# A change to a kernel

A Trainium2 kernel in raw Bass. Each change is traced through the code before it is run; then its result is given, and at the end why.

## The inputs

The reference program's inputs, by name, type and shape:

~~~text
x: float32 [12500, 32]
src: int32 [200000]
dst: int32 [200000]
edge_attr3_2x32: float32 [200000, 2, 32]
edge_attr_4: float32 [200000, 4]
edge_attr_8: float32 [200000, 8]
L0_gnn_W1: float32 [32, 32]
L0_gnn_b1: float32 [32]
L0_gnn_W2s: float32 [32, 64]
L0_gnn_b2s: float32 [64]
L0_gnn_W2d: float32 [32, 64]
L0_gnn_b2d: float32 [64]
L0_gnn_attn: float32 [1, 2, 32]
L2_gnn_W1: float32 [8, 64]
L2_gnn_b1: float32 [64]
L2_gnn_W2: float32 [64, 64]
L2_gnn_b2: float32 [64]
L2_gnn_W3: float32 [64, 256]
L2_gnn_b3: float32 [256]
L2_gnn_Ws: float32 [8, 8]
L2_gnn_Wv: float32 [8, 8]
L3_gnn_w: float32 [4, 32, 32]
L3_gnn_fc_w: float32 [1, 64]
L3_gnn_fc_b: float32 [1]
L3_gnn_bias: float32 [32]
~~~

## The kernel

This version passes the check below. Parts that the changes do not touch are left out, as marked.

~~~python
import concourse.bass as bass
from concourse import mybir
from contextlib import ExitStack
F32 = mybir.dt.float32
I32 = mybir.dt.int32
BF16 = mybir.dt.bfloat16
ALU = mybir.AluOpType
ACT = mybir.ActivationFunctionType
AX = mybir.AxisListType
NODES, REAL_EDGES, FEAT = 12500, 200000, 32
EP = 128
EDGES = EP * 1568
COLS = EDGES // EP
CH = 16
# ... lines 15 to 19 left out
NP = 128
# ... lines 21 to 23 left out
GR = 4
# ... lines 25 to 31 left out
class Chain:
# ... lines 33 to 37 left out
    def mark(self, ins):
        self.link(ins)
        return self.n
    def until(self, n):
        self.eng.wait_ge(self.sem, n)
# ... lines 43 to 52 left out
class Kernel:
# ... lines 54 to 66 left out
    def own(self, name):
        self.owned += 1
        return self.stack.enter_context(self.nc.semaphore(f"{name}_{self.owned}"))
# ... lines 70 to 90 left out
    def wait(self, eng, who, *needs):
        ticking = False
        values = [value if isinstance(value, int) else eng.to_reg(value) for value in needs[1::2]]
        for sem, value in zip(needs[0::2], values):
            if isinstance(value, int):
                if value > 0:
                    eng.wait_ge(sem, value)
            else:
                eng.wait_ge(sem, value)
                ticking = True
        if ticking:
            eng.sem_inc(self.sem("tick_" + who), 1)
# ... lines 103 to 114 left out
def cols(t):
    return bass.ds(t * CH, CH)
def cols2(i):
    return bass.ds(i * (2 * CH), 2 * CH)
def build(nc, A, out):
    top = ExitStack()
    with top:
        K = Kernel(nc, top)
# ... lines 123 to 126 left out
        def sb(stack, name, shape, dt=F32):
            return stack.enter_context(nc.sbuf_tensor(once(name), shape, dt))
        def ps(stack, name, shape, dt=F32):
            return stack.enter_context(nc.psum_tensor(once(name), shape, dt))
# ... lines 131 to 137 left out
        before = sb(top, "before", [128, 128])
# ... lines 139 to 183 left out
        with ExitStack() as st:
# ... lines 185 to 188 left out
            chain_v, chain_p = K.sem("chain_v"), K.sem("chain_p")
# ... lines 190 to 230 left out
        class EdgeMasks:
# ... lines 232 to 237 left out
            def scratch(self, st, ends=None, rows=None, key=None):
# ... lines 239 to 248 left out
                self.rows = ps(st, "rows", [128, 2, 512]) if rows is None else rows
# ... lines 250 to 299 left out
        def node_stage(begin, finish, n_out=FEAT, operand=None, weights=None, gather=None, normal=None, then=None, stores=None, place=None, exps=None, mend=None):
# ... lines 301 to 306 left out
            with ExitStack() as st:
# ... lines 308 to 315 left out
                for n, (_, _, outs) in enumerate(products):
                    spread_w.append(None if wide else sb(st, f"spread_w{n}", [128, 4 * outs]))
                    turned_ps.append(ps(st, f"turned_ps{n}", [128, most, 128]))
                    turned.append(sb(st, f"turned{n}", [128, most, 128]))
                    prod.append(ps(st, f"prod{n}", [NP, -(-SET * outs // 512) * 512]))
# ... lines 321 to 326 left out
                if mend is not None:
# ... lines 328 to 332 left out
                    turn = ps(st, "turn", [FEAT, EP])
                    back = ps(st, "back", [EP, FEAT])
                    rest = [ps(st, f"rest{g}", [NP, SET, FEAT]) for g in range(2)]
                    tails_in, tails_turned, carried, carries_back, carries_spread, rest_made = (K.sem(n) for n in (
                        "tails_in", "tails_turned", "carried", "carries_back", "carries_spread", "rest_made"))
                spread_in, zeroed, begun, varied, rooted, renewed, done, stored, chain_v = (K.sem(n) for n in (
                    "spread_in", "zeroed", "begun", "varied", "rooted", "renewed", "done", "stored0", "chain_v"))
# ... lines 340 to 377 left out
                def _(pe):
# ... lines 379 to 386 left out
                    for g, at in enumerate(sets):
# ... lines 388 to 393 left out
                        for n, (source, w, outs) in enumerate(products):
# ... lines 395 to 398 left out
                            for q, (b, m) in enumerate(pieces):
                                piece = source[:, at.start + b, :] if wide else source[:, at.start + b:at.start + b + m, :].rearrange("p b f -> p (b f)")
                                last = nc.tensor.transpose(turned_ps[n][0:128 if wide else m * FEAT, q, :], piece, ident[:, :])
                            last.then_inc(n_turned[n], 1)
# ... lines 403 to 405 left out
                            for q, (b, m) in enumerate(pieces):
                                k = 128 if wide else m * FEAT
                                last = nc.tensor.matmul(prod[n][:, b * outs:(b + m) * outs], turned[n][0:k, q, :],
                                                        w if wide else spread_w[n][0:k, 0:m * outs], start=True, stop=True)
                            last.then_inc(n_prod[n], 1)
                @block.scalar
                def _(act):
# ... lines 413 to 416 left out
                    def copy(n, g):
                        act.wait_ge(n_turned[n], g + 1)
                        if g:
                            act.wait_ge(n_prod[n], g)
                        pieces = pieces_of(sets[g])
                        full = [q for q, (b, m) in enumerate(pieces) if wide or m == 4]
                        if len(full) < len(pieces):
                            part = pieces[-1][1] * FEAT
                            nc.scalar.copy(turned[n][0:part, len(full), :], turned_ps[n][0:part, len(full), :])
                        nc.scalar.copy(turned[n][:, 0:len(full), :], turned_ps[n][:, 0:len(full), :]).then_inc(n_copied[n], 1)
                    for g in range(SETS):
# ... lines 428 to 431 left out
                        if weights is not None:
                            copy(0, g)
                        if normal == "after":
                            root(g)
                        if then:
                            copy(1, g)
                @block.vector
                def _(dve):
                    c = Chain(dve, chain_v)
# ... lines 441 to 503 left out
        class ListSums:
            def __init__(self, st, width, tables, beside):
                self.width, self.tables, self.beside = width, [edge_rows(table) for table in tables], beside
                held = ps(st, "fresh", [EP, -(-width * (CH + 1) // 512) * 512])
# ... lines 508 to 526 left out
            def store(self, act, t, k, i):
                K.wait(act, "act", self.scanned, t + 1, self.stored[k], i * 16)
                nc.scalar.copy(self.rows[:, k, :, self.width:], self.beside[k]).then_inc(self.tops_copied, 1)
                nc.scalar.copy(self.rows[:, k, :, 0:self.width], self.run[k][:, :, 1:CH + 1].rearrange("p f c -> p c f")).then_inc(self.copied, 1)
                K.wait(act, "act", self.copied, t + 1)
                act.dma_start(self.tables[k][:, cols(i), :], self.rows[:, k, :, :]).then_inc(self.stored[k], 16)
# ... lines 533 to 535 left out
        class RowSums:
            def __init__(self, st, table, buffers=1):
                self.table, self.buffers = edge_rows(table), buffers
                fresh = [ps(st, f"fresh{k}", [EP, FEAT, CH]) for k in range(buffers)]
# ... lines 540 to 548 left out
            def start(self):
                for k in range(2):
                    last = nc.vector.memset(self.keep[k][:, :, 0], 0.0)
                return [last, nc.vector.memset(self.run[1][:, :, CH - 1], 0.0)]
            def mask(self, act, t, k):
                K.wait(act, "act", self.scanned, t - 1)
                flags = by_dst.cont[:, bass.ds(t * CH + 1, CH - 1)].unsqueeze(1).to_broadcast([EP, FEAT, CH - 1])
                nc.scalar.copy(self.keep[k][:, :, 1:CH], flags).then_inc(self.kept, 1)
            def carry(self, c, t, k):
                return c.mark(nc.vector.tensor_tensor(self.so_far[:, :], self.run[1 - k][:, :, CH - 1],
                                                      by_dst.cont[:, bass.ds(t * CH, 1)].to_broadcast([EP, FEAT]), ALU.mult))
            def begin(self, c, k):
                return c.mark(nc.vector.tensor_tensor(self.fresh[k][:, :, 0], self.fresh[k][:, :, 0], self.so_far[:, :], ALU.add))
# ... lines 562 to 568 left out
            def store(self, act, t, k, i):
# ... lines 570 to 573 left out
                nc.scalar.copy(self.rows[:, k * CH:(k + 1) * CH, :], self.run[k][:, :, :].rearrange("p f c -> p c f")).then_inc(self.copied, 1)
# ... lines 575 to 579 left out
        class Spread:
            def __init__(self, st, width, table, masks, psum=False, init=None):
# ... lines 582 to 585 left out
                if psum:
                    held = ps(st, "sheld", [EP, -(-width * (CH + 1) // 512) * 512])
# ... lines 588 to 595 left out
                self.laid, self.spread = K.sem("spread_laid"), K.sem("spread_done")
# ... lines 597 to 605 left out
            def start(self):
                for k in range(2):
                    last = nc.vector.memset(self.keep[k][:, :, 0], 0.0)
                first = self.fresh[0][:, :, 0] if self.psum else self.run[1][:, :, CH]
                return [last, nc.vector.tensor_copy(first, self.init[:, :])]
            def load(self, eng, who, p):
                K.wait(eng, who, self.laid, 2 * p)
                eng.dma_start(self.raw[:, :, :], self.table[:, cols2(p), :]).then_inc(self.raw_in, 16)
            def lay(self, act, t, k, i):
                K.wait(act, "act", self.spread, t - 1)
                flags = self.masks.cont[:, cols(t)].unsqueeze(1).to_broadcast([EP, self.width, CH])
                nc.scalar.copy(self.keep[k][:, :, 1:CH + 1], flags)
# ... lines 618 to 621 left out
                nc.scalar.copy(self.fresh[k][:, :, 1:CH + 1], self.raw[:, k * CH:(k + 1) * CH, :].rearrange("p c f -> p f c")).then_inc(self.laid, 1)
            def scan(self, dve, c, t, k):
                if not self.psum:
                    c.step(nc.vector.tensor_copy(self.fresh[k][:, :, 0], self.run[1 - k][:, :, CH]))
                K.wait(dve, "dve", self.laid, t + 1)
# ... lines 627 to 632 left out
        class SegmentSoftmax:
            def __init__(self, st, e, n_heads, floor):
# ... lines 635 to 645 left out
                self.turn = ps(st, "turn", [n_heads, 2, 512])
                self.back = ps(st, "back", [EP, 2, 512])
# ... lines 648 to 711 left out
        class Starts:
            def __init__(self, st, banks, lists):
                self.counts, self.block_tot, self.start_of, self.end_f = (sb(st, name, [NP, NB]) for name in (
                    "counts", "block_tot", "start_of", "end_f"))
                self.cnt_ps = [ps(banks, f"cnt_ps{n}", [NP, 512])[:, 0:NB] for n in range(lists)]
                sum_ps = ps(banks, "sum_ps", [NP, 512])
# ... lines 718 to 726 left out
            def prefix(self, dve, c, n, first, last, has, base, edges):
# ... lines 728 to 737 left out
                c.link(nc.vector.tensor_copy(last[:, :], end_f[:, :]))
# ... lines 739 to 749 left out
        class Ranks:
            def __init__(self, st, which, chunks, iota, then=None, after=None):
# ... lines 752 to 762 left out
                turn_bank = ps(st, "turn_bank", [NP, 512])
                self.turn_ps = turn_bank[:, 0:GR * 64].bitcast(BF16).rearrange("p (g e) -> p g e", g=GR)
                self.place_ps = turn_bank[:, 384:384 + NB]
                self.own_ps = ps(st, "own_ps", [EP, GR, EP])
                self.cross_ps = ps(st, "cross_ps", [EP, 2, 512])
                self.rank_ps = [ps(st, f"rank_ps{k}", [EP, GR, NB]) for k in range(2)]
# ... lines 769 to 776 left out
            def turn(self, pe, n, k, q):
                K.wait(pe, "pe", self.turned_sb, n, self.place_out, n)
                for g in range(GR):
                    last = nc.tensor.transpose(self.turn_ps[:, g, 0:EP], self.hot_lo[k][:, q * GR + g, :], identb[0:EP, 0:EP])
                last.then_inc(self.turned, 1)
            def rank(self, pe, n, k, q):
                s = q % 2
                K.wait(pe, "pe", self.selected, GR * (n - 1), self.copied_same, n + 1)
                for b in range(GR):
# ... lines 786 to 790 left out
                    last = nc.tensor.matmul(o, self.own_same[s][:, b, :], self.hot_hi[k][:, q * GR + b, :], start=False, stop=True)
                last.then_inc(self.ranked, 1)
# ... lines 793 to 796 left out
            def group(self, pe, r, k, q, last_chunk):
# ... lines 798 to 810 left out
                for a in range(GR - 1):
                    bank, at = self.cross(a, a + 1)
                    later = hot_tb[:, a + 1:GR, :].rearrange("p c e -> p (c e)")
                    last = nc.tensor.matmul(self.cross_ps[:, bank, at:at + (GR - 1 - a) * EP], hot_tb[:, a, :], later, start=True, stop=True)
                last.then_inc(self.samed, 1)
# ... lines 816 to 820 left out
                for g in range(GR):
                    last = nc.tensor.matmul(self.place_ps, self.hot_lo[k][:, q * GR + g, :], self.hot_hi[k][:, q * GR + g, :],
                                            start=False, stop=g == GR - 1)
                last.then_inc(self.placed, 1)
# ... lines 825 to 830 left out
            def take_turned(self, act, n, q):
                K.wait(act, "act", self.turned, n + 1, self.ranked, n - (GROUPS - 1))
                nc.scalar.copy(self.hot_tb[q][:, :, :], self.turn_ps[:, :, 0:EP])
                nc.scalar.copy(self.hot_t[q][:, :, :], self.turn_ps[:, :, 0:EP]).then_inc(self.turned_sb, 1)
            def begin_act(self, act):
                nc.scalar.copy(self.place_sb[0][:, :], base_src[self.which][:, :]).then_inc(self.place_out, 1)
                self.take_turned(act, 0, 0)
            def count_on(self, act, r, k, q, last_chunk):
# ... lines 839 to 843 left out
                nc.scalar.copy(self.cross_same[s][:, :, :], self.cross_ps[:, :, 0:3 * EP]).then_inc(self.copied_same, 1)
                K.wait(act, "act", self.placed, n + 1, self.ranked, n - (GROUPS - 2))
                turning = self.after is not None and n + 1 == self.after * GROUPS
                nc.scalar.copy(self.place_sb[(q + 1) % GROUPS][:, :], base_src[self.then][:, :] if turning else self.place_ps).then_inc(self.place_out, 1)
# ... lines 848 to 850 left out
            def compare(self, lo, hi, t, k, done):
                nc.vector.tensor_tensor(self.hot_lo[k][:, :, :], self.iota[:, 0:128].unsqueeze(1).to_broadcast([EP, CH, 128]),
                                        lo[:, cols(t)].unsqueeze(2).to_broadcast([EP, CH, 128]), ALU.is_equal)
                nc.vector.tensor_tensor(self.hot_hi[k][:, :, :], self.iota[:, 0:NB].unsqueeze(1).to_broadcast([EP, CH, NB]),
                                        hi[:, cols(t)].unsqueeze(2).to_broadcast([EP, CH, NB]), ALU.is_equal).then_inc(done, 1)
# ... lines 856 to 866 left out
        w_agg = sb(top, "w1", [FEAT, FEAT])
        b_agg = sb(top, "b1", [NP, FEAT])
# ... lines 869 to 884 left out
        with ExitStack() as st:
            w, bias = w_first, b_first
            f_s = sb(st, "f_s", [NP, NB, 64])
            def project(c, at, product):
                for half, f in enumerate((f_s, f_d)):
                    side = slice(64 * half, 64 * half + 64)
                    c.link(nc.vector.tensor_tensor(f[:, at, :], product[:, :, side], bias[:, side].unsqueeze(1).to_broadcast([NP, blocks(at), 64]), ALU.add))
# ... lines 892 to 896 left out
        with ExitStack() as st:
# ... lines 898 to 900 left out
            with ExitStack() as time:
# ... lines 902 to 904 left out
                iota_ps = ps(time, "iota_ps", [EP, 512])
                with ExitStack() as banks:
                    N = Starts(time, banks, 2)
                    edge_ps = ps(banks, "edge_ps", [128, 2, 512])
                by_dst.scratch(time, dst_ends, edge_ps, alpha[:, 0, :])
                R = Ranks(time, PTRS, chunks_of(PTRS, 0, PAIRS), iota_ps)
            with ExitStack() as time:
                en_back = [sb(time, f"en_back{s}", [EP, 2 * CH, 64]) for s in range(2)]
                zw = ps(time, "zw", [EP, CH, 64])
                fifth = sb(time, "fifth", [EP, CH, 64])
                r_ps = ps(time, "r_ps", [EP, CH, 64])
                y_top = ps(time, "y_top", [EP, 512])[:, 0:CH * HEADS0].rearrange("p (c h) -> p c h", h=HEADS0)
# ... lines 917 to 920 left out
            gathered = [K.own(f"gathered{k}") for k in range(2)]
# ... lines 922 to 924 left out
            cleared, added, tilted, scored, hots, counted, chain_v, loaded, posed_ahead, brought, multiplied, lowered, base_kept = (
                K.sem(n) for n in ("cleared", "added", "tilted", "scored", "hots", "counted", "chain_v", "loaded", "posed_ahead",
# ... lines 927 to 933 left out
            def _(sp):
                sp.dma_start(attn[:, :], on_all(A["L0_gnn_attn"].rearrange("a h f -> (a h f)"), EP)).then_inc(loaded, 16)
                by_dst.load(sp)
                def body(p, s):
                    K.wait(sp, "sp", gathered[s], p * (BOTH // 2) + (BOTH // 2 if s else BOTH), stored, 16 * p)
# ... lines 939 to 942 left out
            def _(pool):
                def body(p, s):
                    K.wait(pool, "pool", stored, 16 * (p - 1))
                    for g in range(2 * CH):
                        if g % 8 == 0:
                            keep_step(p, g // 4)
                        pool.indirect_dma_start(en[s][:, g, :], None, tab_s0,
                                                bass.IndirectOffsetOnAxis(ap=src_i[:, p * 2 * CH + g:p * 2 * CH + g + 1], axis=0)).then_inc(gathered[s], 16)
# ... lines 951 to 969 left out
            def _(act):
# ... lines 971 to 977 left out
                def lay_rows(t, i, s, k):
                    K.wait(act, "act", rows_in, max(2 * 16, 16 * i + 16) if isinstance(i, int) else 16 * i + 16, multiplied, t)
                    nc.scalar.copy(r_ps[:, :, :], r_in[s][:, k * CH:(k + 1) * CH, :]).then_inc(brought, 1)
# ... lines 981 to 997 left out
                nc.scalar.copy(base_src[PTRS][:, :], R.place_sb[0][:, :]).then_inc(base_kept, 1)
# ... lines 999 to 1032 left out
            def _(pe):
                by_dst.turn(pe)
                def count(n, t, k):
                    K.wait(pe, "pe", hots, t + 1)
                    for g in range(CH):
                        last = nc.tensor.matmul(N.cnt_ps[n], R.hot_lo[k][:, g, :], R.hot_hi[k][:, g, :], start=False, stop=False)
                    last.then_inc(counted, 1)
# ... lines 1040 to 1057 left out
            def _(dve):
                c = Chain(dve, chain_v)
# ... lines 1060 to 1086 left out
                def keep(r, k):
                    c.link(nc.vector.tensor_copy(ends_ahead[:, cols(r)], dst_i[:, cols(R.chunk(r))]))
                    K.wait(dve, "dve", R.selected, (r + 1) * CH)
                    c.step(nc.vector.tensor_copy(pos_ahead[:, cols(r)], R.pos[k][:, :]))
# ... lines 1091 to 1112 left out
                def body(i, s):
                    for k in range(2):
# ... lines 1115 to 1120 left out
                        K.wait(dve, "dve", brought, t + 1)
# ... lines 1122 to 1125 left out
                        topped = c.mark(nc.vector.tensor_reduce(y_top, y_heads, AX.X, ALU.max))
                        K.wait(dve, "dve", tilted, t + 1)
                        sloped = c.mark(nc.vector.tensor_tensor(zw[:, :, :], zw[:, :, :], fifth[:, :, :], ALU.max))
                        c.until(topped)
                        nc.vector.tensor_tensor(y_heads, y_heads, y_top.unsqueeze(3).to_broadcast([EP, CH, HEADS0, FEAT]), ALU.subtract).then_inc(lowered, 1)
                        c.until(sloped)
                        weighted = c.mark(nc.vector.tensor_tensor(zw[:, :, :], zw[:, :, :], attn[:, :].unsqueeze(1).to_broadcast([EP, CH, 64]), ALU.mult))
                        c.until(weighted)
                        nc.vector.tensor_reduce(alpha[:, :, cols(t)].rearrange("p h c -> p c h"),
# ... lines 1135 to 1142 left out
        with ExitStack() as st:
            y_in = [sb(st, f"y{s}", [EP, 2 * CH, 64]) for s in range(2)]
            ZS = 4
            z = [sb(st, f"z{n}", [EP, CH, 64]) for n in range(ZS)]
            total = sb(st, "total", [EP, CH, HEADS0])
            small_ps = ps(st, "small_ps", [EP, 512])
# ... lines 1149 to 1152 left out
            S = RowSums(st, sums, buffers=2)
# ... lines 1154 to 1157 left out
            weighted, exped, divided, added, chain_v = (
                K.sem(n) for n in ("weighted", "exped", "divided", "heads_added", "chain_v"))
# ... lines 1160 to 1172 left out
            def _(pool):
                to_send = (AHEAD - SENT) * CH
                sent_by = lambda t: SENT * CH + t * to_send // (2 * PAIRS)
                def weigh(t, p, s, k):
# ... lines 1177 to 1179 left out
                    at = alpha[:, :, cols(t)].rearrange("p h c -> p c h").unsqueeze(3).to_broadcast([EP, CH, HEADS0, FEAT])
# ... lines 1181 to 1189 left out
            def _(pe):
                def add_heads(t, k):
                    K.wait(pe, "pe", divided, t + 1, S.scanned, t - 1)
                    for n in range(HEADS0):
                        last = nc.tensor.matmul(S.message(k), ident[0:EP, 0:EP], z[t % ZS][:, :, n * FEAT:(n + 1) * FEAT].rearrange("p c f -> p f c"),
                                                start=n == 0, stop=first_chunk(t) and n == HEADS0 - 1)
                    if not first_chunk(t):
                        K.wait(pe, "pe", brought_on, t)
                        last = nc.tensor.matmul(S.message(k)[:, :, 0], ident[0:EP, 0:EP], so_far[k][:, :], start=False, stop=True)
                    last.then_inc(added, 1)
# ... lines 1200 to 1226 left out
            def _(dve):
                c = Chain(dve, chain_v)
# ... lines 1229 to 1274 left out
        with ExitStack() as st:
            w, bias = w_agg, b_agg
            def begin(c, at):
                c.link(nc.vector.tensor_tensor(x[:, at, :], x[:, at, :], bias[:, :].unsqueeze(1).to_broadcast([NP, blocks(at), FEAT]), ALU.add))
# ... lines 1279 to 1283 left out
        def gather_rows(st):
            rows = [sb(st, f"hs{k}", [EP, CH, FEAT]) for k in range(2)]
            gathered = [K.own(f"gathered{k}") for k in range(2)]
            def gather(pool, t, k, keep_step):
                for g in range(CH):
                    if g and g % 4 == 0:
                        keep_step(g // 4)
                    pool.indirect_dma_start(rows[k][:, g, :], None, tab_h,
                                            bass.IndirectOffsetOnAxis(ap=src_i[:, t * CH + g:t * CH + g + 1], axis=0)).then_inc(gathered[k], 16)
            return rows, gathered, gather
        MUL, HID, TPW = 8, 64, 256
        weights = ExitStack()
        w1 = sb(weights, "w1_pairs", [128, CH // 2, 128])
        w2 = sb(weights, "w2_pair", [128, 128])
        w3 = sb(weights, "w3_pair", [128, 2, MUL, 4, MUL])
        b1 = sb(weights, "b1_pair", [128, 1])
        b2 = sb(weights, "b2_pair", [128, 1])
# ... lines 1301 to 1305 left out
        with ExitStack() as st:
            rows, gathered, gather = gather_rows(st)
            S = RowSums(st, sums)
            iota_ps = ps(st, "iota_ps", [EP, 512])[:, 0:128]
            with ExitStack() as banks:
                N = Starts(st, banks, 1)
            LATE_CHUNKS = PAIRS - AHEAD
            R = Ranks(st, PTRS, chunks_of(PTRS, AHEAD, PAIRS) + chunks_of(ROWS, 0, PAIRS), iota_ps, then=ROWS, after=LATE_CHUNKS)
# ... lines 1314 to 1318 left out
            b3_turned = sb(st, "b3_turned", [1, MUL, 4, MUL])
# ... lines 1320 to 1327 left out
            laid, chain_v = K.sem("laid"), K.sem("chain_v")
            block = st.enter_context(nc.Block())
            small = [(w1[n * MUL:(n + 1) * MUL, n // 2, (n % 2) * HID:(n % 2 + 1) * HID], A["L2_gnn_W1"]) for n in range(CH)]
            for o in range(2):
                at = slice(o * HID, (o + 1) * HID)
                small += [(w2[at, at], A["L2_gnn_W2"]), (w3_in[at, o, :], A["L2_gnn_W3"]),
                          (b1[at, :], A["L2_gnn_b1"].unsqueeze(1)), (b2[at, :], A["L2_gnn_b2"].unsqueeze(1))]
            small += [(w3h[:, :, :], A["L3_gnn_w"].rearrange("h f o -> f h o")),
                      (fc[:, :, :].rearrange("p s o -> p (s o)"), on_all(A["L3_gnn_fc_w"][0, :], FEAT)),
                      (fcb[:, :], on_all(A["L3_gnn_fc_b"])), (own_w[0:MUL, 0:MUL], A["L2_gnn_Ws"])]
            for u in range(MUL):
                for m in range(3):
                    at = MUL + 3 * u + m
                    small.append((own_w[at:at + 1, MUL + m:FEAT:3], A["L2_gnn_Wv"][u:u + 1, :]))
# ... lines 1342 to 1358 left out
            def _(pe):
                def count(t, k):
                    K.wait(pe, "pe", hots, t + 1)
                    for g in range(CH):
                        last = nc.tensor.matmul(N.cnt_ps[0], R.hot_lo[k][:, g, :], R.hot_hi[k][:, g, :], start=False, stop=False)
                    last.then_inc(counted, 1)
# ... lines 1365 to 1374 left out
            def _(pool):
                for t in range(2 * PAIRS):
# ... lines 1377 to 1381 left out
                    K.wait(pool, "pool", laid, t - 1)
                    gather(pool, t, t % 2, keep_step)
            @block.scalar
            def _(act):
                for t in range(2 * PAIRS):
# ... lines 1387 to 1394 left out
                    K.wait(act, "act", gathered[k], p * (16 * CH) + 16 * CH, S.scanned, t)
                    nc.scalar.copy(S.message(k), rows[k][:, :, :].rearrange("p c f -> p f c")).then_inc(laid, 1)
# ... lines 1397 to 1399 left out
            def _(dve):
                c = Chain(dve, chain_v)
                for ins in S.start():
                    c.link(ins)
                for w in (w1[:, :, :], w2[:, :], w3_in[:, :, :], own_w[:, :]):
# ... lines 1405 to 1407 left out
                for n in range(4):
                    c.link(nc.vector.tensor_scalar(b3_turned[:, :, n, :], b3[:, n * 64:(n + 1) * 64].rearrange("p (u w) -> p w u", w=MUL),
# ... lines 1410 to 1419 left out
                for n in range(4):
                    c.link(nc.vector.tensor_scalar(w3[:, :, :, n, :], w3_in[:, :, n * 64:(n + 1) * 64].rearrange("p o (u w) -> p o w u", w=MUL),
# ... lines 1422 to 1426 left out
                c.link(nc.vector.tensor_copy(iota_ps, iota_row[0:EP, :]))
                c.link(nc.vector.tensor_scalar(a_src[:, :, HEADS3], node_of[:, :], 1.0, None, ALU.add))
                c.restart()
                R.start()
                def keep(r, k):
                    K.wait(dve, "dve", R.selected, (r + 1) * CH)
                    kept = pos_late[:, cols(r)] if r < LATE_CHUNKS else pos_even[:, cols(r - LATE_CHUNKS)]
                    c.step(nc.vector.tensor_copy(kept, R.pos[k][:, :]))
                def add_up(t, k):
                    S.carry(c, t, k)
                    K.wait(dve, "dve", laid, t + 1)
                    c.join()
                    c.until(S.begin(c, k))
                    S.scan(dve, t, k)
                    c.restart()
                def count(n):
                    K.wait(dve, "dve", counted, n - 1)
                    R.compare(lo_s, hi_s, 2 * n + ROWS, n % 2, hots)
                def ranks(r, k):
                    if r:
                        for q in range(2, GROUPS):
                            R.pick(dve, r * GROUPS - GROUPS + q, 1 - k, q)
                        keep(r - 1, 1 - k)
                    if r < RANKED - 1:
                        R.hot(dve, r + 1, 1 - k)
                    for q in range(2):
                        R.pick(dve, r * GROUPS + q, k, q)
                for t in range(MID):
                    for n in counts_at[t]:
                        count(n)
                    add_up(t, t % 2)
                dve.wait_ge(counted, PAIRS + 1)
                N.prefix(dve, c, 0, first_src[ROWS], last_src[ROWS], has_src[ROWS], base_src[ROWS], HALF)
                R.hot(dve, 0, 0)
                for t in range(MID, 2 * PAIRS):
                    r = t - MID
                    if r < RANKED:
                        ranks(r, r % 2)
                    elif r == RANKED:
                        for q in range(2, GROUPS):
                            R.pick(dve, (RANKED - 1) * GROUPS + q, (RANKED - 1) % 2, q)
                        keep(RANKED - 1, (RANKED - 1) % 2)
                    add_up(t, t % 2)
        K.recycle()
        def begin(c, at):
            c.step(nc.vector.tensor_tensor(agg[:, at, :], agg[:, at, :], of_set(has_dst[:, at]), ALU.mult))
            c.link(nc.vector.tensor_tensor(x[:, at, :], x[:, at, :], agg[:, at, :], ALU.add))
        node_stage(begin, None, gather=[(sums, last_dst, agg)], mend=sums, normal="after", stores=table_of_h)
        with ExitStack() as st:
            rows, gathered, gather = gather_rows(st)
            S = RowSums(st, sums)
            radial_t = [sb(st, f"radial_t{s}", [128, 2, EP]) for s in range(2)]
            sh = sb(st, "sh", [EP, COLS, 4])
            x1 = sb(st, "x1", [128, 2, 4 * EP])
            x2 = [sb(st, f"x2_{k}", [128, 2, 4 * EP]) for k in range(2)]
            hv1 = sb(st, "hv1", [EP, CH, MUL, 3])
            zz = [sb(st, f"zz{k}", [EP, CH, 3, MUL]) for k in range(2)]
            zv = [sb(st, f"zv{k}", [EP, CH, 3, MUL]) for k in range(2)]
# ... lines 1485 to 1499 stand in the diff
            w3_cols = w3[:, :, :, :, :].rearrange("p o w n u -> p (o w n u)")
            b3_cols = b3_rows[:, :, :].rearrange("p o n -> p (o n)")
            @block.sync
            def _(sp):
                def body(i, s):
                    K.wait(sp, "sp", hid, layer1_at(2 * i - 3, 1) + 1)
                    sp.dma_start(radial_t[s][:, :, :], A["edge_attr_8"][2 * i:2 * i + 2, :, :].rearrange("k q p -> q k p")).then_inc(radial_in[s], 16)
                    if i == 1:
                        sp.dma_start(sh[:, :, :], edge_rows(A["edge_attr_4"])).then_inc(sh_in, 16)
                turns(body)
            @block.gpsimd
            def _(pool):
                for t in range(2 * PAIRS):
                    K.wait(pool, "pool", copied_hs, t - 1, prepared, t - 1)
                    gather(pool, t, t % 2, lambda quarter: K.wait(pool, "pool", tpw, 4 * (t - 2) + quarter))
            @block.tensor
# ... lines 1516 to 1529 stand in the diff
                        K.wait(pe, "pe", acted, layer2_at(t, a) + 1, taken, 4 * t + q - 1)
                    else:
                        K.wait(pe, "pe", taken, 4 * t + q - 1)
                    for j in range(2):
                        b = (q % 2) * 2 + j
                        o = tp_ps[q % 2][:, j, :]
                        nc.tensor.matmul(o, x2[k][:, a, b * EP:(b + 1) * EP], w3_cols, start=True, stop=False)
                        last = nc.tensor.matmul(o, ones_b[:, :], b3_cols, start=False, stop=True)
                    last.then_inc(tpw, 1)
                for a in range(2):
                    hidden1(0, a)
                for a in range(2):
                    hidden2(0, a)
                for a in range(2):
                    hidden1(1, a)
                def body(i):
                    for k in range(2):
                        t = 2 * i + k
                        for q in range(4):
                            products(t, k, q)
                            if q < 2 and t + 1 < 2 * PAIRS:
                                hidden2(t + 1, q)
                            if q >= 2 and t + 2 < 2 * PAIRS:
                                hidden1(t + 2, q - 2)
                pairs(body)
            @block.scalar
            def _(act):
                def layer1(t):
# ... lines 1558 to 1578 stand in the diff
                    for k in range(2):
                        t = 2 * i + k
                        more = t + 1 < 2 * PAIRS
# ... lines 1582 to 1587 stand in the diff
                            S.store(act, t - 1, 1 - k, i - 1 + k)
                        if more:
                            copy_hs(t + 1, 1 - k, i + k)
                        if t + 2 < 2 * PAIRS:
                            layer1(t + 2)
                pairs(body)
                lay(2 * PAIRS - 1, 1)
                S.store(act, 2 * PAIRS - 1, 1, PAIRS - 1)
                S.finish(act)
            @block.vector
            def _(dve):
                chains = [Chain(dve, chain_v), Chain(dve, chain_odd)]
                for ins in S.start():
# ... lines 1601 to 1619 stand in the diff
                        t = 2 * i + k
                        c, last_c = chains[k], chains[1 - k]
                        more = not known_ge(t, 2 * PAIRS - 1)
                        def total(q, done):
                            c.until(done)
                            K.wait(dve, "dve", taken, 4 * t + q + 1)
                            four = slice(4 * q, 4 * q + 4)
                            a, b = prod_a[q % 2], prod_b[q % 2]
                            c.link(nc.vector.tensor_reduce(msg[k][:, four, 0:MUL], a[:, :, :, 0:2 * MUL], AX.X, ALU.add))
                            c.link(nc.vector.tensor_reduce(res_p[:, four, :], a[:, :, :, 2 * MUL:3 * MUL], AX.X, ALU.add))
                            return c.mark(nc.vector.tensor_reduce(res_q[:, four, :].rearrange("p c n -> p (c n)"),
                                                                  b[:, :, :, :].rearrange("p n i u -> p (n i) u"), AX.X, ALU.add))
                        made, summed = {}, {}
                        K.wait(dve, "dve", prepared, t + 1, copied_hs, t + 1)
                        last_c.join()
                        for q in range(4):
                            K.wait(dve, "dve", tpw, 4 * t + q + 1)
                            four = slice(4 * q, 4 * q + 4)
                            wts = tp_ps[q % 2][:, :, :].rearrange("p j (o w n) -> p (j o) w n", o=2, w=MUL)
                            if q >= 2:
                                c.until(summed[q - 2])
                            made[q] = c.mark(nc.vector.tensor_tensor(
                                prod_a[q % 2][:, :, :, :], wts[:, :, :, 0:3 * MUL],
                                zz[k][:, four, :, :].rearrange("p c n u -> p c (n u)").unsqueeze(2).to_broadcast([EP, 4, MUL, 3 * MUL]), ALU.mult))
                            nc.vector.tensor_tensor(
                                prod_b[q % 2][:, :, :, :],
                                wts[:, :, :, 3 * MUL:].rearrange("p c w u -> p (c w) u").unsqueeze(2).to_broadcast([EP, 4 * MUL, 3, MUL]),
                                zv[k][:, four, :, :].rearrange("p c i u -> p c (i u)").unsqueeze(2).to_broadcast([EP, 4, MUL, 3 * MUL]),
                                ALU.mult).then_inc(taken, 1)
                            if q == 1:
                                last_c.restart()
                                if not first_chunk(t):
                                    K.wait(dve, "dve", laid, t)
                                    c.until(S.begin(c, 1 - k))
                                    S.scan(dve, t - 1, 1 - k, settle=False)
                            if q == 0:
                                K.wait(dve, "dve", laid, t - 1)
                            else:
                                summed[q - 1] = total(q - 1, made[q - 1])
                        summed[3] = total(3, made[3])
                        c.until(summed[3])
                        crossed = c.mark(nc.vector.tensor_tensor(cross[:, :, :, :], res_p[:, :, :].unsqueeze(3).to_broadcast([EP, CH, MUL, 3]), sh1(t), ALU.mult))
                        K.wait(dve, "dve", S.scanned, t)
                        S.carry(c, t, k)
                        c.until(crossed)
                        nc.vector.tensor_tensor(msg[k][:, :, MUL:FEAT], cross[:, :, :, :].rearrange("p c w i -> p c (w i)"),
                                                res_q[:, :, :], ALU.add).then_inc(messaged, 1)
                        if more:
                            prepare(c, t + 1, 1 - k, i + k)
                pairs(body)
                dve.wait_ge(laid, 2 * PAIRS)
                c = chains[1]
                c.until(S.begin(c, 1))
                S.scan(dve, 2 * PAIRS - 1, 1)
        K.recycle()
        with ExitStack() as st:
            h3 = sb(st, "h3", [NP, NB, FEAT + HEADS3])
            def begin(c, at):
                c.step(nc.vector.tensor_tensor(agg[:, at, :], agg[:, at, :], of_set(has_dst[:, at]), ALU.mult))
                c.link(nc.vector.scalar_tensor_tensor(x[:, at, :], agg[:, at, :], 1.0 / 16, x[:, at, :], ALU.mult, ALU.add))
            def finish(c, at, product):
                c.step(nc.vector.scalar_tensor_tensor(x[:, at, :], product, MUL ** -0.5, x[:, at, :], ALU.mult, ALU.add))
# ... lines 1682 to 1692 left out
        def mend_attention(w_out, b_out):
            wide = FEAT + 1
            heads = [wide, HEADS3, EP]
            with ExitStack() as st:
# ... lines 1697 to 1706 left out
                turn = [ps(st, f"turn{n}", [wide, 2, HEADS3, 128]) for n in range(LISTS)]
                back = [ps(st, f"back{n}", [EP, 2, 512]) for n in range(LISTS)]
                arranged, turned, shifted, exped, scanned, backed, mended, chain_v = (K.sem(n) for n in (
                    "arranged", "turned", "shifted", "exped", "scanned", "backed", "mended", "chain_v"))
# ... lines 1711 to 1721 left out
                def _(pe):
                    for n in range(LISTS):
                        pe.wait_ge(arranged, n + 1)
                        for m in range(2):
                            for j in range(HEADS3):
                                last = nc.tensor.transpose(turn[n][:, m, j, 0:EP], both[n][:, m, j, :], ident[0:EP, 0:EP])
                        last.then_inc(turned, 1)
                    for n in range(LISTS):
                        pe.wait_ge(scanned, n + 1)
                        for m, row in enumerate((carry[n], carry_top[n])):
                            for j in range(HEADS3):
                                last = nc.tensor.transpose(back[n][:, m, j * 64:j * 64 + wide], row[:, j, 0:EP], ident[0:wide, 0:wide])
                        last.then_inc(backed, 1)
# ... lines 1735 to 1743 left out
                def _(dve):
                    c = Chain(dve, chain_v)
# ... lines 1746 to 1811 left out
        with ExitStack() as st:
# ... lines 1813 to 1826 left out
            with ExitStack() as time:
# ... lines 1828 to 1841 left out
                count_up = ps(time, "count_up", [EP, 1024])[:, 0:HCOLS]
                late_ps = ps(time, "late_ps", [EP, 1024])[:, 0:HCOLS]
                bank = ps(time, "bank", [128, 512])
                through = bank[:, :].rearrange("p (n e) -> p n e", n=2 * LISTS)
                keys_ps = ps(time, "keys_ps", [128, 512])
                tail_t, key_back = keys_ps[0:LISTS, 0:EP], keys_ps[0:EP, 256:256 + LISTS]
            weight = [ps(st, f"weight{k}", [EP, 512])[:, 0:HEADS3 * CH].rearrange("p (h c) -> p h c", h=HEADS3) for k in range(LISTS)]
            S = ListSums(st, ATT_SUMS, sums3, [most[k][:, :, 1:CH + 1].rearrange("p h c -> p c h") for k in range(LISTS)])
            gathered = [K.own(f"gathered{s}") for s in range(2)]
# ... lines 1851 to 1855 left out
            (taken, masked, shifted, exped, scored, used, turned, started, keyed, diags, tails_out, tails_turned, firsts,
             firsts_back, throughs, chain_v) = (K.sem(n) for n in (
                "rows_taken", "masked", "shifted", "exped", "scored", "used", "turned", "started", "keyed", "diags", "tails_out",
                "tails_turned", "firsts", "firsts_back", "throughs", "chain_v"))
# ... lines 1860 to 1866 left out
            def _(sp):
# ... lines 1868 to 1878 left out
                def body(i, s):
                    K.wait(sp, "sp", turned, 2 * i - 3, scored_list[ROWS], i - 1)
                    sp.dma_start(rows[ROWS][s][:, :, :], edge_rows(rows_src)[:, cols(i), :]).then_inc(rows_in[s], 16)
                turns(body)
            @block.gpsimd
            def _(pool):
# ... lines 1885 to 1889 left out
                def send(p, s):
                    K.wait(pool, "pool", taken, p + 1)
# ... lines 1892 to 1899 left out
                def body(i, s):
                    K.wait(pool, "pool", turned, 2 * i - 3 + PTRS if i > 1 else 0, scored_list[PTRS], i - 1)
                    for g in range(CH):
                        pool.indirect_dma_start(rows[PTRS][s][:, g, :], None, tab_h3,
                                                bass.IndirectOffsetOnAxis(ap=ptr[:, i * CH + g:i * CH + g + 1], axis=0)).then_inc(gathered[s], 16)
# ... lines 1905 to 1907 left out
            def _(pe):
# ... lines 1909 to 1920 left out
                for n in range(2 * LISTS):
                    last = nc.tensor.matmul(through[:, n, :], ones[0:EP, :], diag[:, n, :], start=True, stop=True)
                last.then_inc(throughs, 1)
                late(late_by(MASKS), LATE)
            @block.scalar
            def _(act):
                def spread(p, s):
                    H.lay(act, 2 * p, 0, p)
                    K.wait(act, "act", H.spread, 2 * p + 1, sent_rows[s], p * (8 * CH) - s * (8 * CH))
                    nc.scalar.copy(pos2[s][:, :], pos_even[:, cols(p)])
                    nc.scalar.copy(out_rows[s][:, :, :], H.rows(0)).then_inc(taken, 1)
# ... lines 1932 to 1934 left out
                def mask(i, k):
                    K.wait(act, "act", shifted, 2 * i + k - 1)
                    nc.scalar.copy(no_cont_h[k][:, :, 1:CH + 1],
                                   no_cont[k][:, cols(i)].unsqueeze(1).to_broadcast([EP, HEADS3, CH])).then_inc(masked, 1)
                def body(i, s):
                    for k in range(LISTS):
                        t = 2 * i + k
                        if k == PTRS:
                            K.wait(act, "act", gathered[s], i * (8 * CH) + (16 - 8 * s) * CH, used, t - 1)
                        else:
                            K.wait(act, "act", rows_in[s], i * 8 + (16 - 8 * s), used, t - 1)
                        nc.scalar.copy(turned_rows[k][:, :, :], rows[k][s][:, :, 0:FEAT].rearrange("p c f -> p f c")).then_inc(turned, 1)
# ... lines 1947 to 1953 left out
                        nc.scalar.copy(S.keep[k][:, 0:ATT, 1:CH + 1].rearrange("p (h f) c -> p h f c", h=HEADS3),
# ... lines 1955 to 1962 left out
            def _(dve):
                c = Chain(dve, chain_v)
# ... lines 1965 to 1983 left out
                def spread(p, s):
                    for k in range(2):
                        H.scan(dve, c, 2 * p + k, k)
                        if k == 0:
                            K.wait(dve, "dve", taken, p + 1)
# ... lines 1989 to 2046 left out
                def scores(i, s, k):
                    t = 2 * i + k
                    if k == PTRS:
                        K.wait(dve, "dve", gathered[s], i * (8 * CH) + (16 - 8 * s) * CH)
# ... lines 2051 to 2054 left out
                    c.step(nc.vector.tensor_tensor(score_in[:, :, :], own_e[k][:, :, cols(i)],
# ... lines 2056 to 2064 left out
                def body(i, s):
                    for k in range(LISTS):
# ... lines 2067 to 2079 left out
                        c.until(multiplied)
# ... lines 2081 to 2087 left out
        with ExitStack() as st:
            w = sb(st, "w_out", [ATT, FEAT])
            bias = sb(st, "b_out", [NP, FEAT])
            mend_attention(w[:, :], bias[:, :])
# ... lines 2092 to 2099 left out
            def begin(c, at):
# ... lines 2101 to 2106 left out
                c.link(nc.vector.tensor_tensor(x[:, at, :], x[:, at, :], bias[:, :].unsqueeze(1).to_broadcast([NP, n, FEAT]), ALU.add))
# ... lines 2108 to 2173 left out
~~~

## The check

Each version is built for the chip and then run in the instruction-level simulator with its race detector on. The run must end, and the outputs must be finite and agree with the reference within bounds. A version can fail by a data race, a semaphore race, a deadlock, NaN or inf, wrong values, a read of memory that it has not written, or a refusal by the build. The simulator fills memory that was never written with NaN and refuses most reads of bytes that still belong to an earlier tile. The race detector takes semaphore waits and drains, with what follows from them, as order. Queue order serves between TensorE's matmuls and transposes, except in the row-tile case below; on another engine it does not order a compute instruction's write after an earlier compute instruction's read, whatever the distance. It also counts as data races, when nothing orders them, two engines on one PSUM bank and 32-partition quadrant, reads included; two matmuls from different row tiles of one tiling mode into one bank and quadrant; and two Pool instructions in which different Q7 cores both read or both write the same 16 partitions, the cores being counted from each operand's start partition. A wait on an engine's compute instruction covers its earlier compute instructions. Most reads of SBUF or PSUM bytes last written under another tensor's name are refused, padding included.

## Change 1, to the kernel above

~~~diff
--- before.py
+++ after.py
@@ -1485,15 +1485,19 @@
             prod_a = [sb(st, f"prod_a{k}", [EP, 4, MUL, 3 * MUL]) for k in range(2)]
             prod_b = [sb(st, f"prod_b{k}", [EP, 4 * MUL, 3, MUL]) for k in range(2)]
             res_p = sb(st, "res_p", [EP, CH, MUL])
-            res_q = sb(st, "res_q", [EP, CH, 3 * MUL])
             cross = sb(st, "cross", [EP, CH, MUL, 3])
             msg = [sb(st, f"msg{k}", [EP, CH, FEAT]) for k in range(2)]
-            hid_ps = ps(st, "hid_ps", [128, 3, 512])
+            HID_BANKS = 2
+            hid_ps = ps(st, "hid_ps", [128, HID_BANKS, 512])
+            beside = ps(st, "beside", [EP, 512])
+            SH_SIZE = 4 * CH
+            sh_ps = [beside[:, k * SH_SIZE:(k + 1) * SH_SIZE].rearrange("p (c n) -> p c n", n=4) for k in range(2)]
+            res_q = beside[:, 2 * SH_SIZE:2 * SH_SIZE + CH * 3 * MUL].rearrange("p (c n) -> p c n", n=3 * MUL)
             tp_ps = [ps(st, f"tp_ps{k}", [EP, 2, 512]) for k in range(2)]
             radial_in = [K.sem(f"radial_in{s}") for s in range(2)]
-            (hid, acted, tpw, taken, chain_v, chain_odd, messaged, laid, copied_hs, prepared, sh_in) = (
+            (hid, acted, tpw, taken, chain_v, chain_odd, messaged, laid, copied_hs, prepared, sh_in, sh_brought) = (
                 K.sem(n) for n in ("hid", "acted", "tpw", "taken", "chain_v", "chain_odd", "messaged",
-                                   "laid", "copied_hs", "prepared", "sh_in"))
+                                   "laid", "copied_hs", "prepared", "sh_in", "sh_brought"))
             block = st.enter_context(nc.Block())
             layer1_at = lambda t, a: 4 * t + a
             layer2_at = lambda t, a: 4 * t + 2 + a
@@ -1516,14 +1520,14 @@
             def _(pe):
                 def hidden1(t, a):
                     u, i = layer1_at(t, a), t // 2
-                    K.wait(pe, "pe", radial_in[i % 2], 16 * (i // 2) + 16, acted, u - 2)
+                    K.wait(pe, "pe", radial_in[i % 2], 16 * (i // 2) + 16, acted, u - HID_BANKS + 1)
                     for b in range(4):
-                        last = nc.tensor.matmul(hid_ps[:, u % 3, b * EP:(b + 1) * EP], w1[:, a * 4 + b, :], radial_t[i % 2][:, t % 2, :], start=True, stop=True)
+                        last = nc.tensor.matmul(hid_ps[:, u % HID_BANKS, b * EP:(b + 1) * EP], w1[:, a * 4 + b, :], radial_t[i % 2][:, t % 2, :], start=True, stop=True)
                     last.then_inc(hid, 1)
                 def hidden2(t, a):
                     u = layer2_at(t, a)
                     K.wait(pe, "pe", acted, layer1_at(t, a) + 1)
-                    nc.tensor.matmul(hid_ps[:, u % 3, 0:4 * EP], w2[:, :], x1[:, a, :], start=True, stop=True).then_inc(hid, 1)
+                    nc.tensor.matmul(hid_ps[:, u % HID_BANKS, 0:4 * EP], w2[:, :], x1[:, a, :], start=True, stop=True).then_inc(hid, 1)
                 def products(t, k, q):
                     a = q // 2
                     if q % 2 == 0:
@@ -1558,21 +1562,25 @@
                     for a in range(2):
                         u = layer1_at(t, a)
                         K.wait(act, "act", hid, u + 1)
-                        nc.scalar.activation(x1[:, a, :], hid_ps[:, u % 3, 0:4 * EP], ACT.Silu, bias=b1[:, 0:1]).then_inc(acted, 1)
+                        nc.scalar.activation(x1[:, a, :], hid_ps[:, u % HID_BANKS, 0:4 * EP], ACT.Silu, bias=b1[:, 0:1]).then_inc(acted, 1)
                 def layer2(t, k):
                     for a in range(2):
                         u = layer2_at(t, a)
                         K.wait(act, "act", hid, u + 1, tpw, 4 * (t - 1))
-                        nc.scalar.activation(x2[k][:, a, :], hid_ps[:, u % 3, 0:4 * EP], ACT.Silu, bias=b2[:, 0:1]).then_inc(acted, 1)
+                        nc.scalar.activation(x2[k][:, a, :], hid_ps[:, u % HID_BANKS, 0:4 * EP], ACT.Silu, bias=b2[:, 0:1]).then_inc(acted, 1)
                 def copy_hs(t, k, i):
                     K.wait(act, "act", gathered[k], (i + 1) * (16 * CH), taken, 4 * (t - 1))
                     nc.scalar.copy(zz[k][:, :, 2, :], rows[k][:, :, 0:MUL]).then_inc(copied_hs, 1)
                 def lay(t, k):
                     K.wait(act, "act", messaged, t + 1, S.scanned, t)
                     nc.scalar.copy(S.message(k), msg[k][:, :, :].rearrange("p c f -> p f c")).then_inc(laid, 1)
+                def bring_sh(t):
+                    nc.scalar.copy(sh_ps[t % 2], sh[:, cols(t), :]).then_inc(sh_brought, 1)
                 layer1(0)
                 layer2(0, 0)
                 layer1(1)
+                act.wait_ge(sh_in, 16)
+                bring_sh(0)
                 copy_hs(0, 0, 0)
                 S.mask(act, 0, 0)
                 def body(i):
@@ -1582,6 +1590,7 @@
                         if t:
                             lay(t - 1, 1 - k)
                         if more:
+                            bring_sh(t + 1)
                             layer2(t + 1, 1 - k)
                             S.mask(act, t + 1, 1 - k)
                         if t:
@@ -1601,19 +1610,18 @@
                     chains[1].link(ins)
                 chains[1].restart()
                 def sh1(t):
-                    return sh[:, cols(t), 1:4].unsqueeze(2).to_broadcast([EP, CH, MUL, 3])
+                    return sh_ps[t % 2][:, :, 1:4].unsqueeze(2).to_broadcast([EP, CH, MUL, 3])
                 def prepare(c, t, k, i):
-                    K.wait(dve, "dve", gathered[k], (i + 1) * (16 * CH))
+                    K.wait(dve, "dve", gathered[k], (i + 1) * (16 * CH), sh_brought, t + 1)
                     hs = rows[k][:, :, 0:MUL]
                     hv = rows[k][:, :, MUL:FEAT].rearrange("p c (u i) -> p c u i", i=3)
-                    sh0 = sh[:, cols(t), 0:1]
+                    sh0 = sh_ps[t % 2][:, :, 0:1]
                     multiplied = c.mark(nc.vector.tensor_tensor(hv1[:, :, :, :], hv, sh1(t), ALU.mult))
                     c.link(nc.vector.tensor_tensor(zv[k][:, :, :, :], hv.rearrange("p c u i -> p c i u"),
                                                    sh0.unsqueeze(3).to_broadcast([EP, CH, 3, MUL]), ALU.mult))
                     c.until(multiplied)
                     c.link(nc.vector.tensor_reduce(zz[k][:, :, 1, :], hv1[:, :, :, :], AX.X, ALU.add))
                     nc.vector.tensor_tensor(zz[k][:, :, 0, :], hs, sh0.to_broadcast([EP, CH, MUL]), ALU.mult).then_inc(prepared, 1)
-                dve.wait_ge(sh_in, 16)
                 prepare(chains[1], 0, 0, 0)
                 def body(i):
                     for k in range(2):
~~~

### Trace

1. Hunks in order.
 - Hunk 1: `res_q` leaves SBUF. `hid_ps` shrinks from 3 to 2 banks. `beside` [EP, 512] F32 is a new PSUM tensor holding `sh_ps[0]`, `sh_ps[1]` and `res_q`. Semaphore `sh_brought` is added.
 - Hunk 2: `hidden1` and `hidden2` index by `u % HID_BANKS`, and `hidden1` waits `acted` at `u - HID_BANKS + 1`.
 - Hunk 3: `layer1` and `layer2` use the same index. `bring_sh` is added, with `act.wait_ge(sh_in, 16)` and `bring_sh(0)` before `copy_hs(0, 0, 0)`.
 - Hunk 4: `bring_sh(t + 1)` sits between `lay(t - 1, 1 - k)` and `layer2(t + 1, 1 - k)`.
 - Hunk 5: `sh1` and `sh0` read `sh_ps[t % 2]`. `prepare` waits `sh_brought, t + 1`. The vector wait on `sh_in` goes.

2. Does PSUM hold it? `fresh0` is 32·16·4 = 2048 bytes, one bank. `hid_ps` takes 2, `beside` 1 and `tp_ps` 2·2 = 4. The sum is 8, as before (1 + 3 + 4). Inside `beside`, SH_SIZE = 64: columns 0-63 are `sh_ps[0]`, 64-127 are `sh_ps[1]`, and 128-511 are `res_q` (16·24 = 384). It ends exactly at 512 columns, so all three share a single 2 KiB bank and the same partitions.

3. Are the operands legal? All writes into `beside` are F32, by ScalarE copy or VectorE `tensor_reduce`. The Trainium skill's PSUM page allows a VectorE instruction at most one tensor input from PSUM. In `prepare`, `hv` and `hs` are SBUF beside `sh1` or `sh0`. In `crossed`, `res_p` is SBUF. In the `messaged` add, `cross` is SBUF and `res_q` PSUM. Each has one PSUM input, so no refusal shows here.

4. Is the two-bank ring ordered? Issue order on the tensor engine gives u = 0, 1, 2, 3, 4, 5, then 6, 7, 8, 9 in the trip t = 0. `hidden1` at u = 4 waits `acted` ≥ 3, so u = 2, the last user of bank 0, has been read. At u = 8 it waits `acted` ≥ 7, covering u = 6. `hidden2` waits `layer1_at(t, a) + 1` = 4t+a+1 = u − 1, the same distance: u = 7 waits 6, covering u = 5. The ring's reuse holds.

5. Can the tighter wait deadlock? Middle trip t = 10: `hidden1(12, 0)` is u = 48 and needs `acted` ≥ 47, meaning `layer2(11)` with a = 0. That activation needs `hid` ≥ 47, which `hidden2(11, 0)` gave after q = 0, and `tpw` ≥ 40, which the products of t = 9 gave. `hidden1(12, 1)` needs 48, from u = 47, issued after q = 1. Before that ACT must pass `lay(9, 1)`, needing `messaged` ≥ 10, from the vector trip 9. Trip 9's products were all issued before those of trip 10. No cycle appears. In the last trip the `t + 2` and `t + 1` guards drop these calls on both sides.

6. Does the startup hang on `sh_in`? The SP body sends `sh` at i = 1, after a wait on `hid` at `layer1_at(-1, 1) + 1` = −2, which is no wait. ACT then receives `sh_in` = 16 without needing the vector engine. Meanwhile PE's `acted` waits need only values already given by `layer1` and `layer2`. The start moves.

7. Who writes `sh_ps` before its reads? `bring_sh(0)` follows the `sh_in` wait and raises `sh_brought` to 1, and `prepare(.., 0, ..)` waits 1. `bring_sh(t + 1)` raises it to t + 2, and `prepare(t + 1)` waits t + 2. The later read of `sh1(t)` in `crossed` is covered by the earlier wait. Data presence holds.

8. Is the overwrite of a slot ordered? `bring_sh(t + 1)` writes slot (t+1) % 2, last read by `crossed` of chunk t − 1. `lay(t - 1)` has waited `messaged` ≥ t, given by an add following that `crossed` through `c.until(crossed)`. For t = 1, slot 0's chunk 0 readers are done. Byte overlap is therefore closed, but the bank as a whole is a separate question.

9. First trip by bank. ACT runs `bring_sh(0)` (count 1), `copy_hs(0, 0, 0)`, `S.mask(act, 0, 0)`, and then, in `body` with t = 0, no `lay`, and `bring_sh(1)`. `copy_hs` waits `gathered[0]` ≥ 256 and `taken` ≥ −4. The mask waits `scanned` ≥ −1, nothing. `bring_sh` itself has no wait. DVE, once `gathered[0]` ≥ 256 and `sh_brought` ≥ 1, reads `sh_ps[0]` three times in `prepare(chains[1], 0, 0, 0)`. `bring_sh(1)` writes columns 64-127 of that bank. No wait on ACT names `prepared`, and none on DVE before those reads names `sh_brought` 2. Both streams are released by the same gathers, so the two accesses are unordered on the same bank and quadrants.

10. Does something later on ACT or DVE restore that order? DVE's `K.wait(dve, "dve", prepared, t + 1, copied_hs, t + 1)` asks `copied_hs` ≥ 1, which precedes `bring_sh(1)`. It also comes after `prepare(0)`. It orders nothing for the pair in step 9.

11. Middle trip t = 10. ACT: `lay(9)` gives `laid` = 10, then `bring_sh(11)` writes `beside`. DVE at q = 1 waits `laid` ≥ 10, runs `S.begin` and `S.scan`, then `total(0, ..)` writes `res_q[:, 0:4, :]` in the same bank. The `laid` increment is on the copy before `bring_sh(11)`, so it does not cover it. `tpw` ≥ 42 needs `acted` only up to `layer2_at(10, 0) + 1`, from the preceding ACT trip. This pair is also unordered. The first `sh_brought` wait covering it is `prepare(11)`, after all four totals. The same holds in the last trip with a chunk ahead, t = 1566.

12. Do bank rules count these? The PSUM page states that two different engines on one bank and 32-partition quadrant collide even at disjoint columns, reads included, and the stated check counts it as a race. Disjoint column ranges give no protection.

13. Weighing: capacity, operand limits, ring distance, first writes and progress all close. The earliest fault is ACT's `bring_sh(1)` against DVE's reads of `sh_ps[0]` in `prepare` for chunk 0, with no ordering chain on any schedule. The pair `bring_sh(t + 1)` against `total(0)` repeats it every trip. The forecast is a data race by PSUM bank conflict in `beside`.

Verdict before the run: it fails with a data race (chance of passing: 4 in 100).

### Result

The version failed with a data race.

~~~text
PsumBankConflict: PSUM bank conflict (core 0): DVE READ(beside) and the earlier Activation WRITE(beside) both use PSUM bank 3, partitions 0-31, and nothing orders them: the earlier instruction is Activation instruction #3407 and engine DVE is only synchronized with Activation instructions through #3404.
Prior Instruction I-57634 : ACT TensorCopy out=[dt.float32@beside_set+64:[[512, 128], [1, 64]]] in=[dt.float32@sh_set+64:[[6272, 128], [1, 64]]]  update:S[sh_brought_s100]++1
Current Instruction I-59823 : DVE TensorTensor wait:S[sh_brought_s100]>=1 out=[dt.float32@hv1_set:[[384, 128], [1, 384]]] in=[dt.float32@hs0_2_set+8:[[512, 128], [32, 16], [1, 24]], dt.float32@beside_set+1:[[512, 128], [4, 16], [0, 8], [1, 3]]] op=AluOpType.mult  update:S[chain_odd_s95]++1
~~~

## Trying a fix

Step 9 found this pair: ACT #3407 writes `beside_set+64`, so it is `bring_sh(1)`, while the DVE read at `beside_set+1` waits only `sh_brought` ≥ 1. Step 11's `res_q` pair needs order too: ACT must wait on `prepared`, and DVE on `sh_brought` before `total(0)`.

~~~diff
--- before.py
+++ after.py
@@ -1576,4 +1576,5 @@
                     nc.scalar.copy(S.message(k), msg[k][:, :, :].rearrange("p c f -> p f c")).then_inc(laid, 1)
                 def bring_sh(t):
+                    K.wait(act, "act", prepared, t)
                     nc.scalar.copy(sh_ps[t % 2], sh[:, cols(t), :]).then_inc(sh_brought, 1)
                 layer1(0)
@@ -1661,4 +1662,6 @@
                                     c.until(S.begin(c, 1 - k))
                                     S.scan(dve, t - 1, 1 - k, settle=False)
+                                if more:
+                                    K.wait(dve, "dve", sh_brought, t + 2)
                             if q == 0:
                                 K.wait(dve, "dve", laid, t - 1)
~~~

`bring_sh(t + 1)` now falls after `prepare(t)` and before `total(0)` of trip t, a window in which DVE leaves `beside` alone. ACT waits `prepared` ≥ t + 1, which needs only `sh_brought` t + 1 and rows already gathered, so no cycle forms. The last trip has no further copy, and `more` drops its wait. The left-out helpers and a hidden second conflict remain the risks. Chance of passing: 88 in 100.

The patched version passed the check.

The run confirms that the two waits order `beside` in the simulator; it was not run on a chip. They cure the fault, keeping `bring_sh` on ScalarE and the packed bank. ScalarE loses the freedom to copy before `prepare(t)` ends. No run tested either wait alone. "needs only `sh_brought` t + 1" is too narrow: for t > 0 `prepare(t)` also follows trip t − 1's work, which `lay(t - 1)` already awaited.

## Why change 1 failed

Two engines may not be unordered on one PSUM bank and 32-partition quadrant, even at disjoint columns, reads included. The rule stands in the check and in the Trainium skill's page "PSUM — Partial Sum Buffer". Before the change `sh` and `res_q` lay in SBUF, so they shared no bank. That page measures overlapping ScalarE and VectorE accesses as an error with wrong data in colliding reads, so a chip is exposed too.

The trace in hindsight. The forecast was right, by the real cause. Step 9 decided it and names exactly the reported pair; step 12 supplies the rule.

Step 11 is false in "t = 1566": COLS is 1568 and CH is 16, giving 98 chunks, so the last trip with a chunk ahead is t = 96. It is also false that `tpw` ≥ 42 needs `acted` only up to `layer2_at(10, 0) + 1` = 43. The tensor engine issues `hidden2(11, 0)` before the products of q = 1, and that waits `acted` ≥ `layer1_at(11, 0) + 1` = 45. That value still comes from the preceding ACT trip, before `bring_sh(11)`, so the pair stays unordered.

The message does not name that pair of `bring_sh(t + 1)` against `total(0, ..)`, and no run showed it by itself; it follows from the printed waits. The patched version orders it by the wait on `sh_brought` ≥ t + 2.

The patched version keeps `HID_BANKS = 2` and the packed `beside`, so its pass agrees with steps 2 to 5 on space, operands, the ring and its progress.

To carry over. When small buffers of two engines are packed into one PSUM bank, check every access by one engine, reads included, against every access by the other in that bank and 32-partition quadrant, disjoint columns included. A wait that orders one slot's bytes does not order the write-ahead to the next slot.
